# A change to a kernel

A Trainium2 kernel in raw Bass. Each change is traced through the code before it is run; then its result is given, and at the end why.

## The inputs

The reference program's inputs, by name, type and shape:

~~~text
L0_attn_hidden_states: float32 [2, 1024, 128]
L0_attn_in_proj_w: float32 [512, 128]
L0_attn_conv_w: float32 [256, 4]
L0_attn_conv_b: float32 [256]
L0_attn_out_proj_w: float32 [128, 256]
L0_attn_log_dt: float32 [256]
L0_attn_A_re: float32 [256, 16]
L0_attn_A_im: float32 [256, 16]
L0_attn_C_re: float32 [256, 16]
L0_attn_C_im: float32 [256, 16]
L0_attn_D_skip: float32 [256]
L0_ffn_wqkv: float32 [2, 128, 1536]
L0_ffn_q_scale: float32 [2, 64]
L0_ffn_k_scale: float32 [2, 64]
L0_ffn_wo: float32 [2, 512, 128]
L0_ffn_ln_g: float32 [2, 128]
L0_ffn_ln_b: float32 [2, 128]
L0_ffn_w1: float32 [2, 128, 682]
L0_ffn_b1: float32 [2, 682]
L0_ffn_w2: float32 [2, 341, 128]
L0_ffn_b2: float32 [2, 128]
~~~

## The kernel

This version passes the check below. Parts that the changes do not touch are left out, as marked.

~~~python
from contextlib import ExitStack
import numpy as np
import concourse.bass as bass
from concourse import mybir
F32 = mybir.dt.float32
BF16 = mybir.dt.bfloat16
ALU = mybir.AluOpType
ACT = mybir.ActivationFunctionType
AX = mybir.AxisListType
P = 128
B, N = 2, 1024
T = B * N
TILES = T // P
SEQ_TILES = N // P
CHUNK = 512
CHUNKS = T // CHUNK
D = 128
H, DH = 8, 64
INNER = H * DH
WIN = 64
DEPTH = 2
HID = D * 4 * 2 // 3
HB = [(f, min(P, HID - f)) for f in range(0, HID, P)]
EPS = 1e-5
MASKED = -1e38
C_ID, C_CEN, C_ONE, C_FLAG, C_W = 0, P, 2 * P, 3 * P, 3 * P + TILES
NPAR = 10
INITS = 8
DIN, NS = 2 * D, 16
GC = P // NS
GR = DIN // GC
TV = list(range(16)) + [16 * a for a in range(8)] + [16 * a + 1 for a in range(8)] + [P]
NTV = len(TV)
SEL = 2 * P - GC
TRING = 2
ARENA = 37920
MIX_LOADS = 8
PI_A = 6.28125
PI_B = float(np.float32(np.round((2 * np.pi - PI_A) * 2 ** 20) / 2 ** 20))
PI_C = float(np.float32(2 * np.pi - PI_A - PI_B))
PI_IN = 3.1415925
MAGIC = 1.5 * 2 ** 23
T_BANKS = 2
def bc(ap, shape):
    return ap.to_broadcast(list(shape))
def build(nc, ins, kpad, out):
    with ExitStack() as ctx:
        def sb(name, shape, dt=F32):
            return ctx.enter_context(nc.sbuf_tensor(name, shape, dt))
        def sem(name):
            return ctx.enter_context(nc.semaphore(name))
# ... lines 52 to 59 left out
        x_main = sb("x_main", [P, T])
        xa = sb("xa", [P, 1 + T])
# ... lines 62 to 79 left out
            def take(*shape):
                nonlocal at
                n = int(np.prod(shape))
                ap = arena[:, at:at + n]
                at += n
                assert at <= ARENA, at
                names = "abcde"[:len(shape)]
                if len(shape) > 1:
                    ap = ap.rearrange(f"p ({' '.join(names)}) -> p {' '.join(names)}",
                                      **{k: v_ for k, v_ in zip(names, shape)})
                return ap
            return take
        common = 2 * CHUNK + CHUNK
        ln = (par[:, 0:1], par[:, 1:2])
# ... lines 94 to 96 left out
        rot_a = take(DEPTH, TILES, 2, DH)
        rot_b = take(DEPTH, TILES, 2, DH)
        raw_c = take(SEQ_TILES, 2, DH)
        raw_s = take(SEQ_TILES, 2, DH)
        qks = take(DEPTH, 2, DH)
# ... lines 102 to 130 left out
        yz = rbd.rearrange("p a b c d e -> p (a b c d e)").rearrange("p (a b) -> p a b", a=4)
        ipw = take(2 * DIN)
        opw = take(2, D)
        sel = take(SEL)
        tv = take(NTV)
# ... lines 136 to 145 left out
        bank = [ctx.enter_context(nc.psum_tensor(f"bank{i}", [P, CHUNK], F32)) for i in range(8)]
        QK = [bank[0], bank[1]]
        SC = [bank[2], bank[3]]
        TB = [bank[4], bank[5]]
        OB = [bank[6], bank[7]]
        WO = bank[7][:, 384:512]
        s_const = sem("s_const")
        s_mask = sem("s_mask")
        s_raw = sem("s_raw")
        s_x = sem("s_x")
        s_wa = sem("s_wa")
        s_wf = sem("s_wf")
        s_rot = sem("s_rot")
        s_init = sem("s_init")
        s_hs = sem("s_hs")
        s_qk = sem("s_qk")
        s_sq = sem("s_sq")
        s_t12 = sem("s_t12")
        s_ss = sem("s_ss")
# ... lines 165 to 182 left out
        s_sqf = sem("s_sqf")
# ... lines 184 to 194 left out
        s_xa = sem("s_xa")
        s_mac = sem("s_mac")
# ... lines 197 to 225 left out
        s_op = sem("s_op")
        s_mix = sem("s_mix")
        s_out = sem("s_out")
        K_SLOT = {(0, 0): 0, (1, 0): 1, (1, 1): 2, (0, 1): 3}
        def xa_count(layers, m):
            return (layers + 2 * m + 1) * CHUNKS
        def t_before(s):
            if isinstance(s, int):
                return sum(len(t_names(r)) for r in range(s))
            return t_before(4) + 6 * (s - 4)
        def t_base(lx):
            return lx * (6 * TILES)
        def steps(eng, step):
            for s in range(4):
                step(s, s % 2)
            with eng.Fori(0, (TILES - 4) // 2) as i:
                step(2 * i + 4, 0)
                step(2 * i + 5, 1)
            for s in range(TILES, TILES + 4):
                step(s, s % 2)
        def past(s, lag):
            return not isinstance(s, int) or s >= lag
        def live(s, lag):
            return not isinstance(s, int) or 0 <= s - lag < TILES
        def t_names(s):
            lags = (("oT", 4), ("qT", 2), ("kT", 2), ("pT0", 3), ("pT1", 3), ("v", 1))
            return [n for n, lag in lags if live(s, lag)]
        def t_uses(s):
            even = t_before(s if isinstance(s, int) else 4) % 2
            return {n: (t_before(s) + j, (even + j) % 2) for j, n in enumerate(t_names(s))}
        def norm_banks(c, ways):
            return (bank[0], bank[1]) if ways == 1 else (bank[c % 2], bank[2 + c % 2])
        def norm_shift(dve, n, n_plain, c, src, ready):
            k = (n - n_plain) * CHUNKS + c
            if c > 1:
                dve.wait_ge(s_cen, n * CHUNKS + c - 1)
            first = int(c % (N // CHUNK) == 0)
            at = c * CHUNK + 1
            dve.wait_ge(*ready)
            dve.tensor_copy(hsh[0:64, c % 2, :], src[0:64, at:at + CHUNK])
            if first:
                dve.memset(hsh[64:128, c % 2, 0:1], 0.0)
            dve.tensor_copy(hsh[64:128, c % 2, first:CHUNK],
                            src[64:128, at - 1 + first:at - 1 + CHUNK]).then_inc(s_hsh, 1)
        def norm_center(pe, n, c, ways, rhs, ready):
            pe.wait_ge(*ready)
            if c >= ways:
                pe.wait_ge(s_csb, n * CHUNKS + c + 1 - ways)
            pe.matmul(norm_banks(c, ways)[0][:, :], center, rhs, start=True, stop=True).then_inc(s_cen, 1)
        def norm_square(act, n, c, ways, dst, off):
            k = n * CHUNKS + c
            src = norm_banks(c, ways)[0]
            act.wait_ge(s_cen, k + 1)
            if c > 1:
                act.wait_ge(s_var, k - 1)
            act.activation(sqf[:, c % 2, :], src[:, :], ACT.Square).then_inc(s_sqf, 1)
            act.activation(dst[:, off + c * CHUNK:off + (c + 1) * CHUNK], src[:, :], ACT.Copy).then_inc(s_csb, 1)
        def norm_var(pe, n, c, ways):
            k = n * CHUNKS + c
            pe.wait_ge(s_sqf, k + 1)
            if c >= ways:
                pe.wait_ge(s_yn, k + 1 - ways)
            for j in range(4):
                last = pe.matmul(norm_banks(c, ways)[1][:, j:j + 1], sqf[:, c % 2, j * P:(j + 1) * P],
                                 ones[:, 0:1], start=True, stop=True, skip_group_check=True)
            last.then_inc(s_var, 1)
        def norm_vare(dve, n, c, ways):
            dve.wait_ge(s_var, n * CHUNKS + c + 1)
            dve.tensor_scalar(vare[:, 4 * c:4 * c + 4], norm_banks(c, ways)[1][:, 0:4], 1.0 / D, EPS,
                              ALU.mult, ALU.add).then_inc(s_vare, 1)
        def norm_pow(pool, n, c):
            pool.wait_ge(s_vare, n * CHUNKS + c + 1)
            pool.tensor_tensor(rstd[:, 4 * c:4 * c + 4], vare[:, 4 * c:4 * c + 4], exp_half[:, 0:4],
                               ALU.pow).then_inc(s_rstd, 1)
        def norm_diag(dve, n, c):
            k = n * CHUNKS + c
            dve.wait_ge(s_rstd, k + 1)
            if c:
                dve.wait_ge(s_rb, k)
            dve.tensor_tensor(diag[:, :, :], bc(ident.unsqueeze(1), (P, 4, P)),
                              bc(rstd[:, 4 * c:4 * c + 4].unsqueeze(2), (P, 4, P)), ALU.mult).then_inc(s_diag, 1)
        def norm_spread(pe, n, c, ways):
            pe.wait_ge(s_diag, n * CHUNKS + c + 1)
            pe.matmul(norm_banks(c, ways)[1][:, :], ones, diag[:, :, :].rearrange("p a b -> p (a b)"),
                      start=True, stop=True).then_inc(s_rb, 1)
        def norm_scale(dve, n, c, ways, dst, off, gb):
            k = n * CHUNKS + c
            dve.wait_ge(s_rb, k + 1)
            dve.wait_ge(s_csb, k + 1)
            d = dst[:, off + c * CHUNK:off + (c + 1) * CHUNK]
            dve.tensor_tensor(d, d, norm_banks(c, ways)[1][:, :], ALU.mult).then_inc(s_yn, 1)
            dve.wait_ge(s_yn, k + 1)
            if gb is not None:
                dve.tensor_scalar(d, d, gb[0], gb[1], ALU.mult, ALU.add).then_inc(s_y, 1)
            else:
                dve.sem_inc(s_y, 1)
                dve.sem_inc(s_xa, 1)
        def norm_pe(pe, n, src, ready):
            for k in range(CHUNKS + 2):
                if k < CHUNKS:
                    norm_center(pe, n, k, 2, src[:, k * CHUNK:(k + 1) * CHUNK], ready(k))
                if 1 <= k <= CHUNKS:
                    norm_var(pe, n, k - 1, 2)
                if k >= 2:
                    norm_spread(pe, n, k - 2, 2)
        def norm_act(act, n, dst, off):
            for c in range(CHUNKS):
                norm_square(act, n, c, 2, dst, off)
        def norm_pool(pool, n):
            for c in range(CHUNKS):
                norm_pow(pool, n, c)
        def norm_dve(dve, n, dst, off, gb):
            for k in range(CHUNKS + 1):
                if k < CHUNKS:
                    norm_vare(dve, n, k, 2)
                if k:
                    norm_diag(dve, n, k - 1)
                    norm_scale(dve, n, k - 1, 2, dst, off, gb)
        def tail_chunk(s):
            return s - TILES if isinstance(s, int) and TILES <= s < TILES + CHUNKS - 1 else None
        def attention_pe(pe, lx, n):
            pe.wait_ge(s_wa, (lx + 1) * 32)
            base, tb = lx * TILES, t_base(lx)
            def done(s, lag):
                return base + s - lag + 1
            def take(uses, name):
                n, b = uses[name]
                if not isinstance(n, int) or n >= T_BANKS:
                    pe.wait_ge(s_Tf, tb + n - 1)
                return TB[b]
            def step(s, p):
                uses = t_uses(s)
                c = tail_chunk(s)
                if c is not None:
                    if c == 0:
                        pe.wait_ge(s_sq, base + TILES)
# ... lines 362 to 385 left out
                    last.then_inc(s_T, 1)
                def prob_t(r):
                    bk = take(uses, f"pT{r}")
                    for j in range(4):
                        last = pe.transpose(bk[:, j * P:(j + 1) * P], prob[:, r, j, :], ident)
                    last.then_inc(s_T, 1)
                if live(s, 3):
                    pe.wait_ge(s_exp, done(s, 3))
                    prob_t(0)
                if live(s, 4):
                    pe.wait_ge(s_Tf, tb + uses["oT"][0] + 1)
                    for j in range(4):
                        last = pe.matmul(WO, wo[:, j, :], oT[:, j, :], start=(j == 0), stop=(j == 3),
                                         skip_group_check=True)
                    last.then_inc(s_wo, 1)
                if live(s, 3):
                    prob_t(1)
                if c is not None:
                    norm_var(pe, n, c, 1)
                if live(s, 2):
# ... lines 406 to 408 left out
                    for r in range(2):
                        pe.matmul(SC[r][:, :], ident_bf[:, :],
                                  bc(masks[:, bass.ds(s - 2, 1), :], (P, 4, P)),
                                  start=True, stop=False, skip_group_check=True)
                    for hb in range(4):
                        for w in range(2):
                            ka = K_SLOT[(p, 0)]
                            kb = K_SLOT[(p, 1)] if w else K_SLOT[(1 - p, 1)]
                            for r in range(2):
                                last = pe.matmul(
                                    SC[r][WIN * w:WIN * (w + 1), hb * P:(hb + 1) * P],
                                    qT[DH * r:DH * (r + 1), hb, WIN * w:WIN * (w + 1)],
                                    kT[DH * r:DH * (r + 1), hb, ka:kb + 1:kb - ka, :],
                                    start=False, stop=True, skip_group_check=True)
                    last.then_inc(s_sc, 1)
# ... lines 424 to 431 left out
                        pe.wait_ge(s_on, done(s, 4))
                        pe.wait_ge(s_res, done(s, 4))
                    q = 1 - p
                    for h in range(H):
                        for w, vv in ((0, vmix[q]), (1, v[q])):
                            last = pe.matmul(OB[h // 4][WIN * w:WIN * (w + 1), (h % 4) * 65:(h % 4 + 1) * 65],
                                             pT[:, h % 2, h // 2, WIN * w:WIN * (w + 1)], vv[:, h, :],
                                             start=True, stop=True, skip_group_check=True)
                    last.then_inc(s_pv, 1)
                if c is not None:
                    norm_spread(pe, n, c, 1)
            steps(pe, step)
        def attention_act(act, lx, n):
            base, tb = lx * TILES, t_base(lx)
            def done(s, lag):
                return base + s - lag + 1
            def empty(uses, name, dst, pattern, **sizes):
                n, b = uses[name]
                act.wait_ge(s_T, tb + n + 1)
                act.activation(dst, TB[b][:, :].rearrange(pattern, **sizes), ACT.Copy).then_inc(s_Tf, 1)
            def step(s, p):
                uses = t_uses(s)
                if live(s, 4):
                    empty(uses, "oT", oT, "p (j c) -> p j c", j=4)
                if tail_chunk(s) is not None:
                    norm_square(act, n, tail_chunk(s), 1, y, 0)
                if live(s, 2):
                    empty(uses, "qT", qT, "p (j c) -> p j c", j=4)
                    a, c = K_SLOT[(p, 0)], K_SLOT[(p, 1)]
                    empty(uses, "kT", kT[:, :, a:c + 1:c - a, :], "p (j h c) -> p j h c", j=4, h=2)
                if live(s, 3):
                    for r in range(2):
                        empty(uses, f"pT{r}", pT[:, r, :, :], "p (j c) -> p j c", j=4)
                if live(s, 0):
                    if past(s, 2):
                        act.wait_ge(s_ss, done(s, 2))
                    for j in range(2):
                        act.wait_ge(s_t12, 2 * (base + s) + j + 1)
                        last = act.activation(sq[p][:, j * INNER:(j + 1) * INNER], QK[j][:, :], ACT.Square)
                    last.then_inc(s_sq, 1)
                if live(s, 2):
                    act.wait_ge(s_mx, done(s, 2))
                    for r in range(2):
                        for j in range(4):
                            last = act.activation(prob[:, r, j, :], SC[r][:, j * P:(j + 1) * P], ACT.Exp,
                                                  bias=mx[:, 4 * r + j:4 * r + j + 1])
                    last.then_inc(s_exp, 1)
                if live(s, 1):
                    if past(s, 3):
                        act.wait_ge(s_pv, done(s, 3))
                    if past(s, 2):
                        act.wait_ge(s_vm, done(s, 2))
                    empty(uses, "v", v[1 - p][:, :, 0:DH], "p (h c) -> p h c", h=H)
            steps(act, step)
        def attention_dve(dve, lx, l, n):
            base, tb = lx * TILES, t_base(lx)
            def done(s, lag):
                return base + s - lag + 1
            def stage(s, p):
                if past(s, 2):
                    dve.wait_ge(s_T, tb + t_before(s))
                dve.tensor_tensor(hs[p][64:128, 0:1], xa[64:128, bass.ds(s * P, 1)],
                                  flag[64:128, bass.ds(s, 1)], ALU.mult)
                dve.tensor_copy(hs[p][0:64, :], xa[0:64, bass.ds(s * P + 1, P)])
                dve.tensor_copy(hs[p][64:128, 1:P], xa[64:128, bass.ds(s * P + 1, P - 1)]).then_inc(s_hs, 1)
            def shift(c):
                norm_shift(dve, n, n - lx, c, xb, (s_res, base + (c + 1) * (CHUNK // P)))
            def step(s, p):
# ... lines 500 to 520 left out
                if live(s, 1):
                    dve.wait_ge(s_sq, done(s, 1))
                    dve.tensor_reduce(ssum[:, :], sq[1 - p].rearrange("p (h d) -> p h d", d=DH), AX.X,
                                      ALU.add).then_inc(s_ss, 1)
                if live(s, 0):
                    if past(s, 2):
                        dve.wait_ge(s_qkn, done(s, 2))
                    row = l * TILES + s
                    ta = rot_a.rearrange("p l t a d -> p (l t) a d")[:, bass.ds(row, 1), :, :]
                    tbb = rot_b.rearrange("p l t a d -> p (l t) a d")[:, bass.ds(row, 1), :, :]
                    for j in range(2):
                        dve.wait_ge(s_qk, 2 * (base + s) + j + 1)
                        src = QK[j][:, :].rearrange("p (h d) -> p h d", h=H)
                        o1 = t1[p][:, j * INNER:(j + 1) * INNER].rearrange("p (h d) -> p h d", h=H)
                        o2 = t2[p][:, j * INNER:(j + 1) * INNER].rearrange("p (h d) -> p h d", h=H)
                        dve.tensor_tensor(o1, src, bc(ta[:, :, j, :], (P, H, DH)), ALU.mult)
                        dve.tensor_tensor(o2[:, :, 0:32], src[:, :, 32:64], bc(tbb[:, :, j, 0:32], (P, H, 32)),
                                          ALU.mult)
                        dve.tensor_tensor(o2[:, :, 32:64], src[:, :, 0:32], bc(tbb[:, :, j, 32:64], (P, H, 32)),
                                          ALU.mult).then_inc(s_t12, 1)
                        if j == 0 and live(s, 1):
                            clip(s)
                elif live(s, 1):
                    clip(s)
                if c is not None:
                    norm_vare(dve, n, c, 1)
                if live(s, 4):
                    dve.wait_ge(s_wo, done(s, 4))
                    t = s - 4
                    dve.tensor_tensor(xb[:, bass.ds(t * P + 1, P)], xa[:, bass.ds(t * P + 1, P)], WO,
                                      ALU.add).then_inc(s_res, 1)
                if live(s, 2):
                    dve.wait_ge(s_sc, done(s, 2))
                    if past(s, 3):
                        dve.wait_ge(s_exp, done(s, 3))
                    for r in range(2):
                        last = dve.tensor_reduce(mx[:, 4 * r:4 * r + 4], SC[r][:, :].rearrange("p (h d) -> p h d", d=P),
                                                 AX.X, ALU.max, negate=True)
                    last.then_inc(s_mx, 1)
                if c is not None:
                    if c < CHUNKS - 2:
                        shift(c + 1)
                    norm_diag(dve, n, c)
                    norm_scale(dve, n, c, 1, y, 0, ln)
                if isinstance(s, int) and s == TILES + 3:
                    shift(CHUNKS - 1)
            def clip(s):
                dve.wait_ge(s_ss, done(s, 1))
                if past(s, 2):
                    dve.wait_ge(s_rn, done(s, 2))
                dve.tensor_scalar(smax[:, :], ssum[:, :], 1e-24, None, ALU.max).then_inc(s_ssm, 1)
            steps(dve, step)
        def attention_pool(pool, lx, n):
            base, tb = lx * TILES, t_base(lx)
            def done(s, lag):
                return base + s - lag + 1
            def step(s, p):
                if live(s, 1):
# ... lines 579 to 584 left out
                    if live(s, 2):
                        pool.wait_ge(s_T, tb + t_uses(s)["kT"][0] + 1)
                    pool.tensor_tensor(qkn.rearrange("p (h d) -> p h d", d=DH),
                                       t1[1 - p].rearrange("p (h d) -> p h d", d=DH),
                                       bc(rn[:, :].unsqueeze(2), (P, 2 * H, DH)), ALU.mult).then_inc(s_qkn, 1)
                if live(s, 0):
                    pool.wait_ge(s_t12, 2 * done(s, 0))
                    pool.tensor_tensor(t1[p], t1[p], t2[p], ALU.add).then_inc(s_add, 1)
                if tail_chunk(s) is not None:
                    norm_pow(pool, n, tail_chunk(s))
            steps(pool, step)
        FB = len(HB)
        LAST = CHUNKS - 1
        def up(u):
            return bank[2 + 2 * (u % 2)], bank[3 + 2 * (u % 2)]
        def ffn_pe(pe, lx, n, m):
            pe.wait_ge(s_wf, (lx + 1) * (16 * (FB + 2)))
            pe.wait_ge(s_exp, (lx + 1) * TILES)
            pe.wait_ge(s_Tf, t_base(lx + 1))
# ... lines 604 to 606 left out
            def down(u):
                c, f = divmod(u, FB)
                _, w = HB[f]
                if f == 0:
                    if c > 1:
                        pe.wait_ge(s_xa, xa_count(lx, m) + c - 1)
                pe.wait_ge(s_hid, kb + u + 1)
                last = pe.matmul(bank[6 + c % 2][:, :], w2[0:w, f, :], hid[0:w, u % 2, :],
                                 start=(f == 0), stop=(f == FB - 1))
                last.then_inc(s_down, 1)
# ... lines 617 to 634 left out
        def ffn_act(act, lx, n):
            kb = lx * (CHUNKS * FB)
            norm_square(act, n, LAST, 1, y, 0)
            for u in range(CHUNKS * FB):
                c, f = divmod(u, FB)
                _, w = HB[f]
                act.wait_ge(s_ag, kb + u + 1)
                if u > 1:
                    act.wait_ge(s_hid, kb + u - 1)
                act.activation(gel[0:w, u % 2, :], up(u)[1][0:w, :], ACT.Gelu,
                               bias=par[0:w, 7 + f:8 + f]).then_inc(s_gel, 1)
        def ffn_dve(dve, lx, n):
            kb = lx * (CHUNKS * FB)
            norm_vare(dve, n, LAST, 1)
            def finish(c):
                dve.wait_ge(s_down, kb + (c + 1) * FB)
                sl = slice(1 + c * CHUNK, 1 + (c + 1) * CHUNK)
                dve.scalar_tensor_tensor(out=xa[:, sl], in0=bank[6 + c % 2][:, :], scalar=par[:, 2:3],
                                         in1=xb[:, sl], op0=ALU.add, op1=ALU.add).then_inc(s_xa, 1)
            for u in range(CHUNKS * FB):
                c, f = divmod(u, FB)
                _, w = HB[f]
                dve.wait_ge(s_gel, kb + u + 1)
                if u > 1:
                    dve.wait_ge(s_down, kb + u - 1)
                dve.scalar_tensor_tensor(out=hid[0:w, u % 2, :], in0=up(u)[0][0:w, :],
                                         scalar=par[0:w, 4 + f:5 + f], in1=gel[0:w, u % 2, :],
                                         op0=ALU.add, op1=ALU.mult).then_inc(s_hid, 1)
                if u == 0:
                    norm_diag(dve, n, LAST)
                if u == 1:
                    norm_scale(dve, n, LAST, 1, y, 0, ln)
                if f == 0 and c:
                    finish(c - 1)
            finish(CHUNKS - 1)
        def layer_norm_index(m, l):
            return 4 * m + 1 + l
        def outer(m):
            return 4 * m
        def main_ready(m):
            return lambda c: (s_x, 16) if m == 0 else (s_mix, CHUNKS)
        def masks_dve(dve):
            dve.tensor_copy(ident_bf[:, :], ident)
            for t in range(0, TILES, SEQ_TILES):
                dve.tensor_copy(masks[:, t, :], raw_m[:, 0, :])
                last = dve.tensor_copy(masks[:, t + 1:t + SEQ_TILES, :], bc(raw_m[:, 1:2, :], (P, SEQ_TILES - 1, P)))
            last.then_inc(s_mask, 1)
        def rotary_dve(dve, m):
            dve.wait_ge(s_raw, 48 * (m + 1))
            for l in range(DEPTH):
                for half in range(B):
                    t = slice(half * SEQ_TILES, (half + 1) * SEQ_TILES)
                    for tab, raw, to, fro in ((rot_a, raw_c, slice(0, DH), slice(0, DH)),
                                              (rot_b, raw_s, slice(0, 32), slice(32, 64)),
                                              (rot_b, raw_s, slice(32, 64), slice(0, 32))):
                        last = dve.tensor_tensor(tab[:, l, t, :, to], raw[:, :, :, to],
                                                 bc(qks[:, l, :, fro].unsqueeze(1), (P, SEQ_TILES, 2, to.stop - to.start)),
                                                 ALU.mult)
            last.then_inc(s_rot, 1)
            dve.wait_ge(s_rot, m + 1)
        def macaron_pe(pe, m):
            norm_pe(pe, outer(m), x_main, main_ready(m))
            with pe.Fori(0, DEPTH) as l:
                lx = l + DEPTH * m
                attention_pe(pe, lx, layer_norm_index(m, l))
                ffn_pe(pe, lx, layer_norm_index(m, l), m)
        def macaron_act(act, m):
            norm_act(act, outer(m), xa, 1)
            with act.Fori(0, DEPTH) as l:
                lx = l + DEPTH * m
                attention_act(act, lx, layer_norm_index(m, l))
                ffn_act(act, lx, layer_norm_index(m, l))
        def macaron_dve(dve, m):
            rotary_dve(dve, m)
            norm_dve(dve, outer(m), xa, 1, None)
            with dve.Fori(0, DEPTH) as l:
                lx = l + DEPTH * m
                dve.wait_ge(s_y, layer_norm_index(m, l) * CHUNKS)
                dve.wait_ge(s_wf, (lx + 1) * (16 * (FB + 2)))
                attention_dve(dve, lx, l, layer_norm_index(m, l))
                ffn_dve(dve, lx, layer_norm_index(m, l))
            dve.wait_ge(s_xa, xa_count(DEPTH * (m + 1), m))
            dve.scalar_tensor_tensor(out=x_main[:, :], in0=xa[:, 1:1 + T], scalar=0.5, in1=x_main[:, :],
                                     op0=ALU.mult, op1=ALU.add).then_inc(s_mac, 1)
        def macaron_pool(pool, m):
            norm_pool(pool, outer(m))
            with pool.Fori(0, DEPTH) as l:
                lx = l + DEPTH * m
                pool.wait_ge(s_y, layer_norm_index(m, l) * CHUNKS)
                pool.wait_ge(s_xa, xa_count(lx, m))
                attention_pool(pool, lx, layer_norm_index(m, l))
                norm_pow(pool, layer_norm_index(m, l), LAST)
        NMIX = outer(0) + 3
        def mixer_pe(pe):
            pe.wait_ge(s_mc, 16 * MIX_LOADS)
            pe.wait_ge(s_g, 1)
            pe.wait_ge(s_mac, 1)
            for g in range(GR):
                q, half = g % (P // GC), g // (P // GC)
                last = pe.matmul(bank[7][:, half * P:(half + 1) * P], sel[:, P - GC - GC * q:2 * P - GC - GC * q],
                                 g_t[:, 0, g, :], start=(q == 0), stop=(q == P // GC - 1), skip_group_check=True)
            last.then_inc(s_kk, 1)
            for c in range(2):
                pe.wait_ge(s_row, c + 1)
                row = pre[1].rearrange("p (g t) -> p g t", g=GR)
                for k in range(GR // 4):
                    n = c * (GR // 4) + k
                    if n > 1:
                        pe.wait_ge(s_ve, n - 1)
                    for j in range(4):
                        last = pe.transpose(bank[n % 2][:, j * P:(j + 1) * P], row[:, 4 * k + j, :], ident)
                    last.then_inc(s_vt, 1)
            pe.wait_ge(s_ve, 2 * (GR // 4))
            norm_pe(pe, NMIX, x_main, lambda c: (s_mac, 1))
            pe.wait_ge(s_ipk, 1)
            u = 0
            for e in range(4):
                for c in range(CHUNKS):
                    if e == 0:
                        pe.wait_ge(s_y, NMIX * CHUNKS + CHUNKS)
                        pe.wait_ge(s_csb, (NMIX + 1) * CHUNKS)
                    if u > 1:
                        pe.wait_ge(s_silu, u - 1)
                    bk = bank[u % 2]
                    at = 1 + c * CHUNK
                    if e < 2:
                        for k in range(4):
                            cut = k if c % 2 == 0 else 0
                            last = pe.matmul(bk[:, cut:CHUNK], ipk[:, 3 - k, e * P:(e + 1) * P],
                                             xa[:, at + cut - k:at + CHUNK - k], start=(k == 0), stop=(k == 3),
                                             skip_group_check=True)
                    else:
                        last = pe.matmul(bk[:, :], ipw[:, e * P:(e + 1) * P], xa[:, at:at + CHUNK],
                                         start=True, stop=True)
                    last.then_inc(s_in, 1)
# ... lines 770 to 791 left out
            for q in range(GR // 4):
# ... lines 793 to 795 left out
                for j in range(4):
                    g = 4 * q + j
                    pe.wait_ge(s_toep[g % TRING], 16 * (g // TRING + 1))
                    for c in range(2):
                        pe.matmul(bank[6 + q % 2][:, j * P:(j + 1) * P], g_t[:, c, g, :],
                                  rbd[:, q % 2, c, j, :, :].rearrange("p h t -> p (h t)"),
                                  start=(c == 0), stop=False, skip_group_check=True)
                    for hh in range(GC):
                        last = pe.matmul(bank[6 + q % 2][:, j * P + hh * TILES:j * P + (hh + 1) * TILES],
                                         toep[:, g % TRING, hh, :], x_tok[:, g * GC + hh, :],
                                         start=False, stop=True, skip_group_check=True)
                    last.then_inc(s_yg, 1)
            pe.wait_ge(s_ye, GR // 4)
            def project(c):
                pe.wait_ge(s_yz, 2 * c + 2)
                if c > 1:
                    pe.wait_ge(s_mix, c - 1)
                for blk in range(2):
                    last = pe.matmul(bank[2 + c % 2][:, :], opw[:, blk, :], yz[:, 2 * (c % 2) + blk, :],
                                     start=(blk == 0), stop=(blk == 1))
                last.then_inc(s_op, 1)
            for c in range(CHUNKS):
                for blk in range(2):
                    n = 2 * c + blk
                    if n > 1:
                        pe.wait_ge(s_yz, n - 1)
                    for j in range(4):
                        last = pe.transpose(bank[n % 2][:, j * P:(j + 1) * P],
                                            ysb[:, blk * P:(blk + 1) * P, 4 * c + j], ident)
                    last.then_inc(s_yt, 1)
                if c:
                    project(c - 1)
            project(CHUNKS - 1)
        def mixer_act(act):
# ... lines 830 to 854 left out
            for n in range(2 * CHUNKS):
                blk, c = divmod(n, CHUNKS)
                act.wait_ge(s_xt, n + 1)
                act.activation(x_tok[:, blk * P:(blk + 1) * P, 4 * c:4 * c + 4].rearrange("p h t -> p t h"),
                               bank[2 + n % 2][:, :].rearrange("p (t h) -> p t h", t=4), ACT.Copy).then_inc(s_xe, 1)
            for q in range(GR // 4):
                act.wait_ge(s_yg, 4 * q + 4)
                act.activation(ysb[:, 4 * q * GC:4 * (q + 1) * GC, :].rearrange("p h t -> p (h t)"),
                               bank[6 + q % 2][:, :], ACT.Copy).then_inc(s_ye, 1)
        def mixer_dve(dve):
            linked = [0]
            def link(ins):
                linked[0] += 1
                ins.then_inc(s_link, 1)
                dve.wait_ge(s_link, linked[0])
            dve.wait_ge(s_mc, 16 * MIX_LOADS)
# ... lines 871 to 873 left out
            a_re, a_im, c_re, c_im = (prm[:, i, :] for i in range(1, 5))
            dve.tensor_tensor(ipk, cw, bc(ipw[:, 0:DIN].unsqueeze(1), (P, 4, DIN)), ALU.mult).then_inc(s_ipk, 1)
            dve.wait_ge(s_dt, 1)
            dve.tensor_tensor(ar, dt, a_re, ALU.mult)
# ... lines 878 to 881 left out
            tvb = bc(tv.unsqueeze(1), (P, GR, NTV))
            dve.tensor_tensor(gt(pre[0][:, 0:n_t]), bc(ar.unsqueeze(2), (P, GR, NTV)), tvb, ALU.mult).then_inc(s_tr, 1)
            link(dve.tensor_tensor(gt(ph), bc(ai.unsqueeze(2), (P, GR, NTV)), tvb, ALU.mult))
            for c, quarter in ((1, 0.0), (0, 0.25)):
# ... lines 886 to 958 left out
            link(dve.tensor_copy(kp[:, :, P - 1:2 * P - 1], bank[7][:, 0:2 * P].rearrange("p (a t) -> p a t", a=2)))
            tt(kp[:, :, P - 1:P], kp[:, :, P - 1:P], chp[:, 2:4].unsqueeze(2), ALU.add).then_inc(s_kp, 1)
            norm_dve(dve, NMIX, xa, 1, None)
            dve.wait_ge(s_kd, 16)
            for n in range(2 * (GR // 4)):
# ... lines 964 to 968 left out
                tt(t4, bank[4 + n % 2][:, :].rearrange("p (g h t) -> p g h t", g=4, h=GC),
                   bc(blockd.unsqueeze(1).unsqueeze(3), (P, 4, GC, TILES)), ALU.mult).then_inc(s_um, 1)
                dve.wait_ge(s_um, n + 1)
                dve.tensor_reduce(ust[:, c, 4 * q:4 * q + 4, :], t4.rearrange("p g h t -> p g t h"), AX.X,
                                  ALU.add).then_inc(s_ur, 1)
            dve.wait_ge(s_ur, 2 * (GR // 4))
            u5 = ust.rearrange("p c g (b j) -> p c g b j", b=B)
# ... lines 976 to 978 left out
            pb = tmp[:, 1, 0:2 * GR * B].rearrange("p (c g b) -> p c g b", c=2, g=GR)
            for j in range(1, SEQ_TILES):
                tt(pa, u5[:, :, :, :, j - 1], wr, ALU.mult)
                tt(pb[:, 0], u5[:, 1, :, :, j - 1], wi, ALU.mult)
                link(tt(pb[:, 1], u5[:, 0, :, :, j - 1], wi, ALU.mult))
                link(tt(u5[:, :, :, :, j], u5[:, :, :, :, j], pa, ALU.add))
                tt(u5[:, 0, :, :, j], u5[:, 0, :, :, j], pb[:, 0], ALU.subtract)
                link(tt(u5[:, 1, :, :, j], u5[:, 1, :, :, j], pb[:, 1], ALU.add))
            s6 = sh.rearrange("p c g (b j) -> p (c g) b j", b=B)
            dve.memset(s6[:, :, :, 0:1], 0.0)
            link(dve.tensor_copy(s6[:, :, :, 1:SEQ_TILES],
                                 ust.rearrange("p c g (b j) -> p (c g) b j", b=B)[:, :, :, 0:SEQ_TILES - 1]))
            for q in range(GR // 4):
                if q > 1:
                    dve.wait_ge(s_yg, 4 * (q - 1))
                for c in range(2):
                    tt(rbd[:, q % 2, c], bc(sh[:, c, 4 * q:4 * q + 4, :].unsqueeze(2), (P, 4, GC, TILES)),
                       bc(blockd.unsqueeze(1).unsqueeze(3), (P, 4, GC, TILES)), ALU.mult).then_inc(s_r, 1)
            def residual(c):
                dve.wait_ge(s_op, c + 1)
                xm = x_main[:, c * CHUNK:(c + 1) * CHUNK]
                tt(xm, xm, bank[2 + c % 2][:, :], ALU.add).then_inc(s_mix, 1)
            for n in range(2 * CHUNKS):
                c, blk = divmod(n, 2)
                dve.wait_ge(s_yt, n + 1)
                if blk == 0 and c > 1:
                    dve.wait_ge(s_op, c - 1)
                tt(yz[:, 2 * (c % 2) + blk, :], bank[n % 2][:, :], zs[blk][:, c * CHUNK:(c + 1) * CHUNK],
                   ALU.mult).then_inc(s_yz, 1)
                if blk and c:
                    residual(c - 1)
            residual(CHUNKS - 1)
        def mixer_pool(pool):
            norm_pool(pool, NMIX)
        def mixer_sync(sp):
            sp.wait_ge(s_mac, 1)
            for dst, name in ((prm, "prm"), (tv, "tv"), (blockd, "blockd"), (sel, "sel"), (ipw, "ipw"), (opw, "opw"),
                              (cw, "cw"), (chp, "chp")):
                sp.dma_start(dst, ins[name]).then_inc(s_mc, 16)
            sp.wait_ge(s_kp, 1)
            sp.dma_start(kpad.rearrange("(a p) t -> p a t", p=P), kp).then_inc(s_kd, 16)
            sp.wait_ge(s_kd, 16)
            for g in range(GR):
                if g >= TRING:
                    sp.wait_ge(s_yg, g - TRING + 1)
                src = bass.AP(tensor=kpad.tensor, offset=kpad.offset + g * GC * 2 * P, ap=[[1, P], [2 * P, GC], [1, P]])
                sp.dma_start(toep[:, g % TRING, :, :], src).then_inc(s_toep[g % TRING], 16)
        block = ctx.enter_context(nc.Block())
        @block.sync
        def _(sp):
            sp.dma_start(consts[:, :], ins["consts"]).then_inc(s_const, 16)
            sp.dma_start(x_main[:, :], ins["x"]).then_inc(s_x, 16)
            sp.dma_start(raw_m, ins["masks"]).then_inc(s_const, 16)
            def rotary_loads():
                sp.dma_start(raw_c, ins["rot_c"]).then_inc(s_raw, 16)
                sp.dma_start(raw_s, ins["rot_s"]).then_inc(s_raw, 16)
                sp.dma_start(qks, ins["qks"]).then_inc(s_raw, 16)
            rotary_loads()
            for lx in range(2 * DEPTH):
                l = lx % DEPTH
                if lx:
                    sp.wait_ge(s_wo, lx * TILES)
                sp.dma_start(wqkv[:, :], ins["wqkv"][l]).then_inc(s_wa, 16)
                sp.dma_start(wo[:, :, :], ins["wo"][l].rearrange("(j p) n -> p j n", p=P)).then_inc(s_wa, 16)
                if lx:
                    sp.wait_ge(s_xa, xa_count(lx, (lx - 1) // DEPTH))
                sp.dma_start(w1[:, :], ins["w1"][l]).then_inc(s_wf, 16)
                for f, (at, w) in enumerate(HB):
                    sp.dma_start(w2[0:w, f, :], ins["w2"][l][at:at + w, :]).then_inc(s_wf, 16)
                sp.dma_start(par[:, :], ins["par"][l]).then_inc(s_wf, 16)
                if lx == DEPTH:
                    mixer_sync(sp)
                    sp.wait_ge(s_mix, CHUNKS)
                    rotary_loads()
            sp.wait_ge(s_mac, 2)
            sp.dma_start(out, x_main[:, :]).then_inc(s_out, 16)
            sp.wait_ge(s_out, 16)
        @block.gpsimd
        def _(pool):
            pool.memset(exp_half[:, :], -0.5).then_inc(s_init, 1)
            pool.memset(xa[:, 0:1], 0.0).then_inc(s_init, 1)
            pool.memset(xb[:, 0:1], 0.0).then_inc(s_init, 1)
            pool.memset(kT[:, :, :, :], 0.0).then_inc(s_init, 1)
            for i in range(2):
                pool.memset(v[i][:, :, :], 1.0).then_inc(s_init, 1)
                pool.memset(vmix[i][:, :, :], 0.0).then_inc(s_init, 1)
            pool.wait_ge(s_init, INITS)
            pool.wait_ge(s_const, 32)
            macaron_pool(pool, 0)
            mixer_pool(pool)
            macaron_pool(pool, 1)
        @block.scalar
        def _(act):
            act.wait_ge(s_init, INITS)
            macaron_act(act, 0)
            mixer_act(act)
            macaron_act(act, 1)
        @block.vector
        def _(dve):
            dve.wait_ge(s_const, 32)
            masks_dve(dve)
            dve.wait_ge(s_init, INITS)
            macaron_dve(dve, 0)
            mixer_dve(dve)
            macaron_dve(dve, 1)
        @block.tensor
        def _(pe):
            pe.wait_ge(s_const, 32)
            pe.wait_ge(s_mask, 1)
            macaron_pe(pe, 0)
            mixer_pe(pe)
            macaron_pe(pe, 1)
def shape_constants():
# ... lines 1092 to 1106 left out
    half = np.arange(0, DH, 2, dtype=np.float32)
# ... lines 1108 to 1114 left out
    c = np.stack([np.tile(cos * sc, 2) * qk_scale, np.tile(cos / sc, 2)], 1)
# ... lines 1116 to 1122 left out
def kernel(**inputs):
# ... lines 1124 to 1151 left out
    for name, arr in arrays.items():
        arr = np.ascontiguousarray(arr)
        feeds["in_" + name] = arr
        aps[name] = nc.dram_tensor("in_" + name, arr.shape, mybir.dt.from_np(arr.dtype), kind="ExternalInput").ap()
    out = nc.dram_tensor("out_x", (P, T), F32, kind="ExternalOutput").ap()
    kpad = nc.dram_tensor("kpad", (DIN, 2 * P), F32, kind="Internal").ap()
# ... lines 1158 to 1161 left out
~~~

## The check

Each version is built for the chip and then run in the instruction-level simulator with its race detector on. The run must end, and the outputs must be finite and agree with the reference within bounds. A version can fail by a data race, a semaphore race, a deadlock, NaN or inf, wrong values, a read of memory that it has not written, or a refusal by the build. The simulator fills memory that was never written with NaN and refuses most reads of bytes that still belong to an earlier tile.

## Change 1, to the kernel above

~~~diff
--- before.py
+++ after.py
@@ -334,15 +334,17 @@
         def norm_pool(pool, n):
             for c in range(CHUNKS):
                 norm_pow(pool, n, c)
-        def norm_dve(dve, n, dst, off, gb):
+        def norm_dve(dve, n, dst, off, gb, beside=None):
             for k in range(CHUNKS + 1):
                 if k < CHUNKS:
                     norm_vare(dve, n, k, 2)
+                    if beside is not None:
+                        beside(k)
                 if k:
                     norm_diag(dve, n, k - 1)
                     norm_scale(dve, n, k - 1, 2, dst, off, gb)
-        def tail_chunk(s):
-            return s - TILES if isinstance(s, int) and TILES <= s < TILES + CHUNKS - 1 else None
+        def tail_chunk(s, lag=0):
+            return s - lag - TILES if isinstance(s, int) and 0 <= s - lag - TILES < CHUNKS - 1 else None
         def attention_pe(pe, lx, n):
             pe.wait_ge(s_wa, (lx + 1) * 32)
             base, tb = lx * TILES, t_base(lx)
@@ -392,6 +394,8 @@
                 if live(s, 3):
                     pe.wait_ge(s_exp, done(s, 3))
                     prob_t(0)
+                if tail_chunk(s, 1) is not None:
+                    norm_spread(pe, n, tail_chunk(s, 1), 1)
                 if live(s, 4):
                     pe.wait_ge(s_Tf, tb + uses["oT"][0] + 1)
                     for j in range(4):
@@ -438,8 +442,6 @@
                                              pT[:, h % 2, h // 2, WIN * w:WIN * (w + 1)], vv[:, h, :],
                                              start=True, stop=True, skip_group_check=True)
                     last.then_inc(s_pv, 1)
-                if c is not None:
-                    norm_spread(pe, n, c, 1)
             steps(pe, step)
         def attention_act(act, lx, n):
             base, tb = lx * TILES, t_base(lx)
@@ -542,6 +544,11 @@
                             clip(s)
                 elif live(s, 1):
                     clip(s)
+                if tail_chunk(s, 1) is not None:
+                    norm_diag(dve, n, tail_chunk(s, 1))
+                    if tail_chunk(s, 1) == 0:
+                        dve.wait_ge(s_wf, (lx + 1) * (16 * (FB + 2)))
+                    norm_scale(dve, n, tail_chunk(s, 1), 1, y, 0, ln)
                 if c is not None:
                     norm_vare(dve, n, c, 1)
                 if live(s, 4):
@@ -560,8 +567,6 @@
                 if c is not None:
                     if c < CHUNKS - 2:
                         shift(c + 1)
-                    norm_diag(dve, n, c)
-                    norm_scale(dve, n, c, 1, y, 0, ln)
                 if isinstance(s, int) and s == TILES + 3:
                     shift(CHUNKS - 1)
             def clip(s):
@@ -672,26 +677,24 @@
         def outer(m):
             return 4 * m
         def main_ready(m):
-            return lambda c: (s_x, 16) if m == 0 else (s_mix, CHUNKS)
+            return lambda c: (s_x, 16 * (c + 1)) if m == 0 else (s_mix, c + 1)
         def masks_dve(dve):
             dve.tensor_copy(ident_bf[:, :], ident)
             for t in range(0, TILES, SEQ_TILES):
                 dve.tensor_copy(masks[:, t, :], raw_m[:, 0, :])
                 last = dve.tensor_copy(masks[:, t + 1:t + SEQ_TILES, :], bc(raw_m[:, 1:2, :], (P, SEQ_TILES - 1, P)))
             last.then_inc(s_mask, 1)
-        def rotary_dve(dve, m):
+        def rotary_dve(dve, m, part):
             dve.wait_ge(s_raw, 48 * (m + 1))
-            for l in range(DEPTH):
-                for half in range(B):
-                    t = slice(half * SEQ_TILES, (half + 1) * SEQ_TILES)
-                    for tab, raw, to, fro in ((rot_a, raw_c, slice(0, DH), slice(0, DH)),
-                                              (rot_b, raw_s, slice(0, 32), slice(32, 64)),
-                                              (rot_b, raw_s, slice(32, 64), slice(0, 32))):
-                        last = dve.tensor_tensor(tab[:, l, t, :, to], raw[:, :, :, to],
-                                                 bc(qks[:, l, :, fro].unsqueeze(1), (P, SEQ_TILES, 2, to.stop - to.start)),
-                                                 ALU.mult)
+            l, half = divmod(part, B)
+            t = slice(half * SEQ_TILES, (half + 1) * SEQ_TILES)
+            for tab, raw, to, fro in ((rot_a, raw_c, slice(0, DH), slice(0, DH)),
+                                      (rot_b, raw_s, slice(0, 32), slice(32, 64)),
+                                      (rot_b, raw_s, slice(32, 64), slice(0, 32))):
+                last = dve.tensor_tensor(tab[:, l, t, :, to], raw[:, :, :, to],
+                                         bc(qks[:, l, :, fro].unsqueeze(1), (P, SEQ_TILES, 2, to.stop - to.start)),
+                                         ALU.mult)
             last.then_inc(s_rot, 1)
-            dve.wait_ge(s_rot, m + 1)
         def macaron_pe(pe, m):
             norm_pe(pe, outer(m), x_main, main_ready(m))
             with pe.Fori(0, DEPTH) as l:
@@ -705,17 +708,18 @@
                 attention_act(act, lx, layer_norm_index(m, l))
                 ffn_act(act, lx, layer_norm_index(m, l))
         def macaron_dve(dve, m):
-            rotary_dve(dve, m)
-            norm_dve(dve, outer(m), xa, 1, None)
+            norm_dve(dve, outer(m), xa, 1, None, lambda part: rotary_dve(dve, m, part))
+            dve.wait_ge(s_rot, CHUNKS * (m + 1))
             with dve.Fori(0, DEPTH) as l:
                 lx = l + DEPTH * m
                 dve.wait_ge(s_y, layer_norm_index(m, l) * CHUNKS)
-                dve.wait_ge(s_wf, (lx + 1) * (16 * (FB + 2)))
                 attention_dve(dve, lx, l, layer_norm_index(m, l))
                 ffn_dve(dve, lx, layer_norm_index(m, l))
-            dve.wait_ge(s_xa, xa_count(DEPTH * (m + 1), m))
-            dve.scalar_tensor_tensor(out=x_main[:, :], in0=xa[:, 1:1 + T], scalar=0.5, in1=x_main[:, :],
-                                     op0=ALU.mult, op1=ALU.add).then_inc(s_mac, 1)
+            for c in range(CHUNKS):
+                dve.wait_ge(s_xa, xa_count(DEPTH * (m + 1) - 1, m) + c + 1)
+                xm = x_main[:, c * CHUNK:(c + 1) * CHUNK]
+                dve.scalar_tensor_tensor(out=xm, in0=xa[:, 1 + c * CHUNK:1 + (c + 1) * CHUNK], scalar=0.5, in1=xm,
+                                         op0=ALU.mult, op1=ALU.add).then_inc(s_mac, 1)
         def macaron_pool(pool, m):
             norm_pool(pool, outer(m))
             with pool.Fori(0, DEPTH) as l:
@@ -728,7 +732,7 @@
         def mixer_pe(pe):
             pe.wait_ge(s_mc, 16 * MIX_LOADS)
             pe.wait_ge(s_g, 1)
-            pe.wait_ge(s_mac, 1)
+            pe.wait_ge(s_mac, CHUNKS)
             for g in range(GR):
                 q, half = g % (P // GC), g // (P // GC)
                 last = pe.matmul(bank[7][:, half * P:(half + 1) * P], sel[:, P - GC - GC * q:2 * P - GC - GC * q],
@@ -745,7 +749,7 @@
                         last = pe.transpose(bank[n % 2][:, j * P:(j + 1) * P], row[:, 4 * k + j, :], ident)
                     last.then_inc(s_vt, 1)
             pe.wait_ge(s_ve, 2 * (GR // 4))
-            norm_pe(pe, NMIX, x_main, lambda c: (s_mac, 1))
+            norm_pe(pe, NMIX, x_main, lambda c: (s_mac, CHUNKS))
             pe.wait_ge(s_ipk, 1)
             u = 0
             for e in range(4):
@@ -1011,7 +1015,7 @@
         def mixer_pool(pool):
             norm_pool(pool, NMIX)
         def mixer_sync(sp):
-            sp.wait_ge(s_mac, 1)
+            sp.wait_ge(s_mac, CHUNKS)
             for dst, name in ((prm, "prm"), (tv, "tv"), (blockd, "blockd"), (sel, "sel"), (ipw, "ipw"), (opw, "opw"),
                               (cw, "cw"), (chp, "chp")):
                 sp.dma_start(dst, ins[name]).then_inc(s_mc, 16)
@@ -1027,7 +1031,8 @@
         @block.sync
         def _(sp):
             sp.dma_start(consts[:, :], ins["consts"]).then_inc(s_const, 16)
-            sp.dma_start(x_main[:, :], ins["x"]).then_inc(s_x, 16)
+            for c in range(CHUNKS):
+                sp.dma_start(x_main[:, c * CHUNK:(c + 1) * CHUNK], ins["x"][:, c * CHUNK:(c + 1) * CHUNK]).then_inc(s_x, 16)
             sp.dma_start(raw_m, ins["masks"]).then_inc(s_const, 16)
             def rotary_loads():
                 sp.dma_start(raw_c, ins["rot_c"]).then_inc(s_raw, 16)
@@ -1050,9 +1055,10 @@
                     mixer_sync(sp)
                     sp.wait_ge(s_mix, CHUNKS)
                     rotary_loads()
-            sp.wait_ge(s_mac, 2)
-            sp.dma_start(out, x_main[:, :]).then_inc(s_out, 16)
-            sp.wait_ge(s_out, 16)
+            for c in range(CHUNKS):
+                sp.wait_ge(s_mac, CHUNKS + c + 1)
+                sp.dma_start(out[:, c * CHUNK:(c + 1) * CHUNK], x_main[:, c * CHUNK:(c + 1) * CHUNK]).then_inc(s_out, 16)
+            sp.wait_ge(s_out, 16 * CHUNKS)
         @block.gpsimd
         def _(pool):
             pool.memset(exp_half[:, :], -0.5).then_inc(s_init, 1)
~~~

### Trace

1. The hunks, in order.
 - `norm_dve` gains `beside(k)`, called after `norm_vare`.
 - `tail_chunk` gains a lag.
 - PE: `norm_spread` moves to one step later, before the `wo` matmuls (bank[1], s_rb).
 - DVE: `norm_diag` and `norm_scale` move to one step later, with the s_wf wait placed at lagged chunk 0 (diag, y, par).
 - The same pair is removed from its old place.
 - `main_ready`: s_x 16*(c+1), or s_mix c+1.
 - `rotary_dve` is cut into parts (rot_a, rot_b, s_rot).
 - `macaron_dve`: new s_rot total, the s_wf wait dropped, the final update in four chunks on s_mac.
 - `mixer_pe` and `mixer_sync`: s_mac CHUNKS.
 - SP: x is loaded by four DMAs on s_x, and the output is stored by four DMAs on s_out.

2. `tail_chunk` arithmetic: TILES=16, CHUNKS=4. Lag 0 gives s=16,17,18 for chunks 0,1,2. Lag 1 gives s=17,18,19 for chunks 0,1,2. `steps` runs through s=19, so all three are scaled. LAST=3 stays in ffn. Inside Fori s is not an int, so both return None.

3. Can the tail deadlock? At s=17 PE does `norm_spread(0)` and waits s_diag n*4+1. DVE at s=17 issues `norm_diag(0)`, which waits s_rstd. Pool issued `norm_pow(0)` at s=16 after vare(0), and PE issued var(0) at s=16. Before the spread PE waits s_exp for tile 14, which comes from mx computed at DVE step 16. DVE then waits s_rb, supplied by the spread, which is ahead of the `wo` matmuls, while DVE's residual wait on s_wo comes after the scale. PE's var(1) at s=17 waits s_yn k+1-1, given by scale(0) in the same DVE step, ahead of `norm_vare(1)`. At s=19 spread(2) meets diag(2) alike; LAST's var follows in the ffn with s_yn for chunk 2 supplied. No cycle shows in the printed lines; parts of the PE and DVE steps are left out.

4. Bank[1] and diag in the tail: var(0) writes bank[1], vare(0) reads it, rstd and diag follow, then spread(0) overwrites it. Var(1) waits s_yn. Diag(c) waits s_rb k. Each reuse has a semaphore chain.

5. Is par read before it lands, now that the s_wf wait is gone from the loop head? The reader in the attention tail is `norm_scale(..., ln)`, with ln = par[:,0:2]. `if tail_chunk(s, 1) == 0: dve.wait_ge(s_wf, ...)` precedes the first one at s=17. DVE's ffn reads come later on DVE. SP's loads wait on s_wo and s_xa of the former layer, not on DVE's present attention. Ordered.

6. Rotary parts: `divmod(part, 2)` gives (0,0),(0,1),(1,0),(1,1), covering both layers and both halves. Each part adds 1, so macaron 0 waits 4 and macaron 1 waits 8. At m=1 part 0 waits s_raw 96. SP issues those loads after s_mix 4, and all residuals precede it on DVE. Tables are complete before attention. Good.

7. Final update: m=0 uses xa_count(1,0)=8, plus c+1, giving 9..12, and the last layer's finish increments run in order on DVE. m=1 uses xa_count(3,1)=24, giving 25..28, and the old total xa_count(4,1)=28 agrees. s_mac reaches 4 then 8. The output waits are 5,6,7,8. The s_out wait is only for the total of 64, which no partial mix of the four stores can meet early.

8. s_mix at m=1. Residual(c) adds bank[2+c%2] into x_main chunk c and increments s_mix. The old wait was s_mix 4 for every centre; now centre 0 waits 1 and centre 1 waits 2. Centre 0 writes bank[0]: the last yz read is covered by project(3)'s `wait_ge(s_yz, 8)`. Then at k=1 PE issues `norm_var(0)`, which writes bank[2]. Does anything hold it until residual(2) has read bank[2]? Its waits are s_sqf only, since c < ways. The s_sqf increment depends on s_cen; PE has so far seen s_mix 2 (project(3) and centre 1). Residual(2) gives s_mix 3. Nothing printed orders the matmul behind that read. Likewise norm_var(1) on bank[3] follows centre 2's wait for 3, while residual(3) gives 4. This is an unordered PSUM bank access in the second macaron: a data race, though in time DVE may well have finished.

9. s_x. The SP lines issue four copies of x_main[:, c*512:(c+1)*512] back to back, each `.then_inc(s_x, 16)`, with no wait between. PE waits (s_x, 16) for centre 0, 32 for centre 1, 48 for centre 2, 64 for centre 3. Does 16 mean chunk 0 has landed? Each of these DMAs spreads over 16 engines (128 partitions), and each engine posts +1 after its own data. Suppose 15 engines have finished chunk 0 and one of them has already finished chunk 1: 15+1 = 16, and the wait passes with one engine's 8 partitions of chunk 0 outstanding. The Trainium skill's DMA page says exactly this: two in-flight DMAs sharing one semaphore can satisfy a 16·(k+1) wait early, and the same queue gives no completion order. Only 64 is safe. The three lower waits can be met by different increments.

10. Does another wait close step 9? PE earlier waits s_const 32 and s_mask 1. The masks DMA is issued after the x loads, but its landing states nothing about theirs, because completion is not FIFO per issuing engine. Other multi-DMA semaphores (s_raw 48, s_wa 32, s_wf, s_mc) are awaited only for totals, and toep uses one semaphore per ring slot. So the s_x partial waits remain open.

11. Weighing: the s_x waits occur at the very first centring matmul, long before the bank[2] hazard in macaron 1. They are a semaphore fault by structure, on any schedule, since all four loads are in flight together. The bank[2]/bank[3] race is second. The rest of the change closes. The forecast is a semaphore race on s_x; the chief alternative is a data race, should the detector treat same-queue loads as ordered.

Verdict before the run: it fails with a semaphore race (chance of passing: 6 in 100).

### Result

The version failed with a data race.

~~~text
PsumBankConflict: PSUM bank conflict (core 0): PE WRITE(bank2) and the earlier DVE READ(bank2) both use PSUM bank 2, partitions 0-31, and nothing orders them: the earlier instruction is DVE instruction #936 and engine PE is only synchronized with DVE instructions through #935.
Prior Instruction I-2776 : DVE TensorTensor wait:S[s_op]>=3 out=[dt.float32@x_main_set+1024:[[2048, 128], [1, 512]]] in=[dt.float32@x_main_set+1024:[[2048, 128], [1, 512]], dt.float32@bank2_set:[[512, 128], [1, 512]]] op=AluOpType.add  update:S[s_mix]++1
Current Instruction I-5274 :  PE Matmult wait:S[s_sqf]>=17 out=[dt.float32@bank2_set:[[512, 128], [1, 1]]] in=[dt.float32@consts_set+256:[[400, 128], [1, 1]], dt.float32@arena_set:[[37920, 128], [1, 128]]] start_tensor_calc=True stop_tensor_calc=True tile_size=(128, 128) tile_position=(0, 0) 
~~~

## Trying a fix

Step 8 found it: I-5274 is `norm_var(0)` on bank2, I-2776 is `residual(2)` at s_op 3, which supplies s_mix 3. Centre 1 must wait 3 and centre 2 must wait 4, covering bank[3]. Step 9's shared s_x remains unsafe on silicon; each load needs its own semaphore.

~~~diff
--- before.py
+++ after.py
@@ -153,5 +153,5 @@
         s_mask = sem("s_mask")
         s_raw = sem("s_raw")
-        s_x = sem("s_x")
+        s_x = [sem(f"s_x{c}") for c in range(CHUNKS)]
         s_wa = sem("s_wa")
         s_wf = sem("s_wf")
@@ -678,5 +678,5 @@
             return 4 * m
         def main_ready(m):
-            return lambda c: (s_x, 16 * (c + 1)) if m == 0 else (s_mix, c + 1)
+            return lambda c: (s_x[c], 16) if m == 0 else (s_mix, min(2 * c + 1, CHUNKS))
         def masks_dve(dve):
             dve.tensor_copy(ident_bf[:, :], ident)
@@ -1033,5 +1033,5 @@
             sp.dma_start(consts[:, :], ins["consts"]).then_inc(s_const, 16)
             for c in range(CHUNKS):
-                sp.dma_start(x_main[:, c * CHUNK:(c + 1) * CHUNK], ins["x"][:, c * CHUNK:(c + 1) * CHUNK]).then_inc(s_x, 16)
+                sp.dma_start(x_main[:, c * CHUNK:(c + 1) * CHUNK], ins["x"][:, c * CHUNK:(c + 1) * CHUNK]).then_inc(s_x[c], 16)
             sp.dma_start(raw_m, ins["masks"]).then_inc(s_const, 16)
             def rotary_loads():
~~~

The s_mix waits become 1, 3, 4, 4, so each `norm_var` write follows the residual reads of its bank, and centre 0 still starts early. PE has issued every projection before these waits, so no cycle arises. Three more semaphores are used; an unprinted use of s_x would break. A fault in arena overlap or the moved tail could still be hidden, but the printed chains look closed. Chance of passing: 85 in 100.

The patched version passed the check.

The run confirms that the reported conflict is gone and nothing else fails; it was not run on a chip. The patch cures the fault, but "must wait 3" is too strong: a wait just before `norm_var` would also serve. Centre 1 now waits for `residual(2)` and centre 2 for `residual(3)`, which their own reads do not need. The s_x hunk was not tested alone. "Remains unsafe on silicon" is also too strong, because PE waits for `s_const` 32 before any `s_x` wait, as explained below.

## Why change 1 failed

The deciding rule is the Trainium skill's PSUM page: two engines may not access one bank and quadrant together. In the passing kernel `(s_mix, CHUNKS)` put all four residuals ahead of centre 0, and so ahead of every bank the norm writes. On a chip an overlap raises `PSUM_COLLISION` and can corrupt the read. Nothing orders the pair, though how often it would overlap was not run.

The trace in hindsight. Step 8 found the exact pair, but step 11 ranked it second and forecast a semaphore race on s_x. Step 11 called the s_x fault one "on any schedule", assuming without evidence that the simulator's check rejects `(s_x, 16 * (c + 1))`. Without an earlier wait that covers all the loads, the early pass would need engines of two DMAs to finish in a particular interleaving, so it would be possible, not certain to occur. The bank pair needed no such assumption, because the printed waits leave it unordered. The message comes from the second macaron, so the run had passed the s_x waits without an objection.

Step 9 describes a real hazard of in-flight DMAs that share a semaphore, but step 10 is wrong that the masks load states nothing about the x loads. The Trainium skill's DMA page says that an engine's semaphore increment lands only after every earlier write from that engine. SP issues the masks load after the four x loads. If it runs on all 16 engines, as its 128 partitions suggest (the shape of `ins["masks"]` is in left-out lines), PE's wait for `s_const` 32 covers all four x loads. With `s_x[c]` each load has its own semaphore, and the waits no longer rest on that.

Step 8's second pair, `norm_var(1)` against `residual(3)` on bank 3, follows from the code but was not reported; centre 2's wait for s_mix 4 now orders it.

To carry over. When one wait for all chunks becomes a wait per chunk, list every PSUM bank the consumer's later instructions write, and check that the last reader of each is still ordered before them. Give loads in flight together separate semaphores if they are awaited one by one and no earlier wait covers them all.
